# A one-element GpSimd memset after each gather in the two steady-state gather loops

A Trainium2 kernel in raw Bass, reviewed for correctness before it was run.

## The reference

~~~python
import numpy as np
import jax
import jax.numpy as jnp
def _softmax(x, axis=-1):
    return jax.nn.softmax(x, axis=axis)
def _gelu(x):
    return jax.nn.gelu(x, approximate=True)
def _silu(x):
    return jax.nn.silu(x)
def _sigmoid(x):
    return jax.nn.sigmoid(x)
def _layernorm(x, axis=-1, eps=1e-05):
    m = jnp.mean(x, axis=axis, keepdims=True)
    v = jnp.var(x, axis=axis, keepdims=True)
    return (x - m) / jnp.sqrt(v + eps)
def _scatter_add(tgt, idx, src, axis=0):
    return tgt.at[idx].add(src)
def _segment_sum(src, seg, n):
    return jax.ops.segment_sum(src, seg, n)
kernel_name = 'mk_gnn_preln_d2_gnn_r8_c01074'
def setup_inputs(seed: int=0):
    np.random.seed(seed)
    _w = jnp.asarray
    def _rec_inputs():
        import jax
        import jax.numpy as jnp
        _gk = jax.random.key(seed)
        x = -0.0005121 + 1.001 * jax.random.normal(jax.random.fold_in(_gk, 1), (12500, 64), jnp.float32)
        _s = jax.random.randint(jax.random.fold_in(_gk, 2), (100000,), 0, 12500, jnp.int32)
        _d = jax.random.randint(jax.random.fold_in(_gk, 3), (100000,), 0, 12500, jnp.int32)
        _loop = jnp.arange(12500, dtype=jnp.int32)
        src = jnp.concatenate([_s, _d, _loop])
        dst = jnp.concatenate([_d, _s, _loop])
        _o = jnp.argsort(dst, stable=True)
        src = src[_o]
        dst = dst[_o]
        edge_attr_8 = 0.000398945 + 1.00003 * jax.random.normal(jax.random.fold_in(_gk, 12), (212500, 8), jnp.float32)
        edge_type_16 = jax.random.randint(jax.random.fold_in(_gk, 14), (212500,), 0, 16, jnp.int32)
        return (x, src, dst, edge_attr_8, edge_type_16)
    x, src, dst, edge_attr_8, edge_type_16 = _rec_inputs()
    def _L0_gnn_setup():
        import jax, jax.numpy as jnp
        import numpy as np
        N_NODES = 6250
        N_EDGES = 100000
        D_IN = 64
        D_OUT = 64
        NUM_RELS = 16
        key = jax.random.key(seed)
        k1, k2, k3, k4, k5 = jax.random.split(key, 5)
        feat = jax.random.normal(k1, (N_NODES, D_IN), dtype=jnp.float32)
        weight = jax.random.normal(k2, (NUM_RELS, D_IN, D_OUT), dtype=jnp.float32) * 0.05
        src = jax.random.randint(k3, (N_EDGES,), 0, N_NODES, dtype=jnp.int32)
        dst = jax.random.randint(k4, (N_EDGES,), 0, N_NODES, dtype=jnp.int32)
        etypes = jax.random.randint(k5, (N_EDGES,), 0, NUM_RELS, dtype=jnp.int32)
        return {'feat': feat, 'weight': weight, 'src': src, 'dst': dst, 'etypes': etypes}
    _L0_gnn_all = _L0_gnn_setup()
    _L0_gnn_in = {k: v for k, v in _L0_gnn_all.items() if k in ('weight',)}
    del _L0_gnn_all
    def _L1_gnn_setup():
        import jax, jax.numpy as jnp
        import numpy as np
        N_NODES = 6250
        E_EDGES = 100000
        IN_F = 64
        OUT_F = 64
        EDGE_F = 8
        key = jax.random.key(seed)
        ks = jax.random.split(key, 6)
        x = jax.random.normal(ks[0], (N_NODES, IN_F), dtype=jnp.float32)
        edge_index = jax.random.randint(ks[1], (2, E_EDGES), 0, N_NODES, dtype=jnp.int64)
        edge_attr = jax.random.normal(ks[2], (E_EDGES, EDGE_F), dtype=jnp.float32)
        fan_in1 = 2 * IN_F + EDGE_F
        W1 = jax.random.normal(ks[3], (fan_in1, OUT_F), dtype=jnp.float32) / np.sqrt(fan_in1)
        b1 = jnp.zeros((OUT_F,), dtype=jnp.float32)
        W2 = jax.random.normal(ks[4], (OUT_F, OUT_F), dtype=jnp.float32) / np.sqrt(OUT_F)
        b2 = jnp.zeros((OUT_F,), dtype=jnp.float32)
        return {'x': x, 'edge_index': edge_index, 'edge_attr': edge_attr, 'W1': W1, 'b1': b1, 'W2': W2, 'b2': b2}
    _L1_gnn_all = _L1_gnn_setup()
    _L1_gnn_in = {k: v for k, v in _L1_gnn_all.items() if k in ('W1', 'b1', 'W2', 'b2')}
    del _L1_gnn_all
    return {'x': x, 'src': src, 'dst': dst, 'edge_attr_8': edge_attr_8, 'edge_type_16': edge_type_16, 'L0_gnn_weight': _L0_gnn_in['weight'], 'L1_gnn_W1': _L1_gnn_in['W1'], 'L1_gnn_b1': _L1_gnn_in['b1'], 'L1_gnn_W2': _L1_gnn_in['W2'], 'L1_gnn_b2': _L1_gnn_in['b2']}
def reference(x, src, dst, edge_attr_8, edge_type_16, L0_gnn_weight, L1_gnn_W1, L1_gnn_b1, L1_gnn_W2, L1_gnn_b2):
    import jax
    import jax.numpy as jnp
    def _L0_gnn_ref(feat, weight, src, dst, etypes):
        import jax, jax.numpy as jnp
        import numpy as np
        N_NODES = 6250
        N_EDGES = 100000
        D_IN = 64
        D_OUT = 64
        NUM_RELS = 16
        num_rels = weight.shape[0]
        h_src = feat[src]
        msg = jnp.zeros((h_src.shape[0], weight.shape[2]), dtype=feat.dtype)
        for r in range(num_rels):
            mask = etypes == r
            msg = msg + h_src * mask[:, None].astype(feat.dtype) @ weight[r]
        out = jax.ops.segment_sum(msg, dst, num_segments=feat.shape[0])
        return out
    def _L1_gnn_ref(x, edge_index, edge_attr, W1, b1, W2, b2):
        import jax, jax.numpy as jnp
        import numpy as np
        N_NODES = 6250
        E_EDGES = 100000
        IN_F = 64
        OUT_F = 64
        EDGE_F = 8
        src, dst = (edge_index[0], edge_index[1])
        msg_input = jnp.concatenate([x[src], x[dst], edge_attr], axis=1)
        h = jax.nn.relu(msg_input @ W1 + b1)
        msg = h @ W2 + b2
        out = jax.ops.segment_sum(msg, dst, num_segments=x.shape[0])
        return out
    edge_index = jnp.stack([src, dst])
    h = jnp.maximum(_layernorm(x, axis=-1), 0.0)
    x = x + _L0_gnn_ref(h, L0_gnn_weight, src, dst, edge_type_16)
    h = jnp.maximum(_layernorm(x, axis=-1), 0.0)
    x = x + _L1_gnn_ref(h, edge_index, edge_attr_8, L1_gnn_W1, L1_gnn_b1, L1_gnn_W2, L1_gnn_b2)
    return x
_drawn_inputs = setup_inputs
def setup_inputs(seed=0):
    import zlib
    import numpy as np
    out = dict(_drawn_inputs(seed))
    spreads = {'L1_gnn_b1': (0.0, 0.1), 'L1_gnn_b2': (0.0, 0.1)}
    factors = {}
    for name, (base, spread) in spreads.items():
        noise = np.random.default_rng([zlib.crc32(name.encode()), seed]).standard_normal(out[name].shape)
        drawn = base * np.exp(spread * noise) if base else spread * noise
        out[name] = jnp.asarray(drawn.astype(out[name].dtype))
    for name, factor in factors.items():
        out[name] = (out[name] * factor).astype(out[name].dtype)
    return out
~~~

## The kernel before

This version passed the check below.

Parts that the change does not touch are left out, as marked.

~~~python
import concourse.bass as bass
import concourse.mybir as mybir
from concourse.alu_op_type import AluOpType as ALU
from contextlib import ExitStack
def gnn_kernel(nc, x, src, dst, edge_attr, edge_type, rel_weight, w1, b1, w2, b2, out):
    fp32, i32 = mybir.dt.float32, mybir.dt.int32
    ACT = mybir.ActivationFunctionType
    X = mybir.AxisListType.X
    ENG = mybir.EngineType
    P = 128
    N, D = x.shape
    E, F = edge_attr.shape
    R = rel_weight.shape[0]
    T = 8
    GE = T * P
    G = -(-E // GE)
    LAST = E - GE
    DUP = GE * (G - 1) - LAST
    SKIP = DUP // P
    HG = G // 2
    U = 8
    V = 4
    B = 4
    NIT = G // U
    W0 = 16
    W1N = P
    C0 = R * W0
    W1 = P
    NP = G // 2
    T2 = T // 2
    Q = 2 * T2
    CP, CI = 120, 4
    CN = CP * CI
    NC = NIT - 1
    LP, LI = 125, 4
    LN0 = NC * CN
    NCOL = NC * CI + LI
    AC = 4
    NA = NC // AC + 2
    KA = D + 1
    ACCN = N + P
    BP = 125
    NT = E // P
    AHEAD = U
    EG = 6
    NWL = 2 + 4 + T + 4
    GB = G + B
    PG = 2
    NK = NA + EG // PG
    FAR = float(1 << 20)
    DONE = 2
    EVEN = (HG - 1) // 16 * 16
    IDS = 16 * 4
    assert PG * T == AC * CI and U - EG == PG and EG < U and G % U == 0 and G % 2 == 0 and LN0 + LP * LI == N and 0 < DUP and NC % AC == 1 and U == 8
    ctx = ExitStack()
    with ctx:
        def sb(name, shape, dt):
            return ctx.enter_context(nc.sbuf_tensor(name, shape, dt))
        def sem(name):
            return ctx.enter_context(nc.semaphore(name))
        def dram(name, shape, dt):
            return nc.dram_tensor(name, shape, dt, kind="Internal").ap()
        h_table = dram("h_table", (N, D), fp32)
        p_table = dram("p_table", (N, D), fp32)
        q_table = dram("q_table", (N + P, D), fp32)
        SROWS = P * (-(-(N + P) // P))
        sums0 = dram("sums0", (SROWS, KA), fp32)
        sums1 = dram("sums1", (SROWS, KA), fp32)
        acc = sb("acc", [P, ACCN], fp32)
        xs = sb("xs", [P, NCOL, D], fp32)
        src_tab = sb("src_tab", [P, G, T], i32)
        key0 = sb("key0", [P, G + 1, T], fp32)
        key1 = sb("key1", [P, GB, T], fp32)
        key_w = sb("key_w", [P, GB], fp32)
        head_rel = sb("head_rel", [HG, 2, T], fp32)
        head_f = sb("head_f", [HG, 2, P], fp32)
        base_row = sb("base_row", [1, G], i32)
        heads_i = sb("heads_i", [Q, NP, 2], i32)
        heads_f = sb("heads_f", [Q, NP, 2], fp32)
        key_p = sb("key_p", [P, NP, 2], fp32)
        place = sb("place", [P, 2, 2 * W1], fp32)
        nodes_t = sb("nodes_t", [P, 2 * D], fp32)
        spread = sb("spread", [Q, P], fp32)
        spread_first = sb("spread_first", [Q, P], fp32)
        slot_row_i = sb("slot_row_i", [1, P], i32)
        slot_row = sb("slot_row", [1, P], fp32)
        idx = sb("idx", [P, U, T], i32)
        rows = sb("rows", [P, U, T, D], fp32)
        onehot = sb("onehot", [P, 2, T, C0], fp32)
        slots = sb("slots", [P, 2, R, P], fp32)
        relus = sb("relus", [P, 2, T, KA], fp32)
        q_blk = sb("q_blk", [P, 2, T * D], fp32)
        z_blk = sb("z_blk", [P, T * D], fp32)
        z_slot = sb("z_slot", [P, U, KA], fp32)
        blocks = sb("blocks", [P, T], fp32)
        one_row = sb("one_row", [1, P], fp32)
        b1_row = sb("b1_row", [1, 2, 2, D], fp32)
        attr = sb("attr", [P, U, T * F], fp32)
        attr_t = sb("attr_t", [2 * T * F, U // 2, P], fp32)
        q_win = sb("q_win", [P, V, D], fp32)
        stage = sb("stage", [P, LP * LI], fp32)
        xc = sb("xc", [P, LI, D], fp32)
        sq = sb("sq", [P, LI, D], fp32)
        h = sb("h", [P, LI, D], fp32)
        h_t = sb("h_t", [P, LI // 2, LP], fp32)
        pq_out = sb("pq_out", [P, 2, LI, D], fp32)
        stat = sb("stat", [P, 4, LI], fp32)
        stat_a = sb("stat_a", [P, NK, 4, AC * CI], fp32)
        first_src = sb("first_src", [EG * T, P], i32)
        first_f = sb("first_f", [EG * T, P], fp32)
        ident = sb("ident", [P, P], fp32)
        iota_i = sb("iota_i", [P, C0], i32)
        iota_f = sb("iota_f", [P, C0], fp32)
        zero = sb("zero", [P, 1], fp32)
        ones = sb("ones", [P, 1], fp32)
        eps = sb("eps", [P, 1], fp32)
        zrows = sb("zrows", [P, D], fp32)
        w_types = sb("w_types", [P, R, 2 * D], fp32)
        w_attr = sb("w_attr", [2 * T * F, T, D], fp32)
        again = sb("again", [P, DUP], fp32)
        limit_i = sb("limit_i", [HG, 2], i32)
        limit = sb("limit", [HG, 2], fp32)
        w1ab = sb("w1ab", [P, 2, 2 * D], fp32)
        w2b = sb("w2b", [KA, D], fp32)
        extremes = sb("extremes", [P, 6], fp32)
        flag = sb("flag", [1, 1], i32)
        def edge_list(n, dt):
            v = acc[0:HG, n * 2 * GE:(n + 1) * 2 * GE]
            return (v.bitcast(i32) if dt == i32 else v).rearrange("g (a e) -> g a e", a=2)
        dst_i, src_i, typ_i = edge_list(0, i32), edge_list(1, i32), edge_list(2, i32)
        off0 = edge_list(3, i32)
        src_f, key0_g, key1_g = edge_list(1, fp32), edge_list(4, fp32), edge_list(2, fp32)
        flat_oh = onehot[:].rearrange("p a b c -> p (a b c)")
        of_group = flat_oh.rearrange("p (k u c) -> p k u c", k=4, u=U)
        oh1, oh1_t, placer, placer_t = (of_group[:, k] for k in range(4))
        relu_rows = relus[:].rearrange("p b t k -> p b (t k)")[:, :, 0:T * D]
        PW = AC * CI
        ring = lambda v, n: v[:, n * PW * D:(n + 1) * PW * D].rearrange("p (i d) -> p i d", d=D)
        xc_a = [ring(flat_oh, n) for n in range(4)] + [rows[:, EG:U].rearrange("p u t d -> p (u t) d")]
        XR = len(xc_a)
        sq_a = [ring(slots[:].rearrange("p b r s -> p (b r s)"), n) for n in range(2)]
        sq_first = relus[:, :, :, 0:D].rearrange("p b t d -> p (b t) d")
        presum = slots[:].rearrange("p b r s -> p b (r s)")
        s_row = slots[:].rearrange("p b r s -> p (b r s)")
        s_prod = s_row[:, 0:R * D].rearrange("p (r m) -> p r m", m=D)
        s_eq, s_tri, s_tmp = flat_oh[:, 0:P], flat_oh[:, P:2 * P], flat_oh[:, 2 * P:3 * P]
        s_gt = flat_oh[:, 3 * P:4 * P]
        s_msg = flat_oh[:, 4 * P:4 * P + KA]
        s_comb = flat_oh[:, 5 * P:5 * P + KA]
        s_dstf, s_typf = flat_oh[:, 6 * P:6 * P + 1], flat_oh[:, 6 * P + 1:6 * P + 2]
        s_dup, s_row_f = flat_oh[:, 6 * P + 2:6 * P + 3], flat_oh[:, 6 * P + 3:6 * P + 4]
        s_spare, s_tail = flat_oh[:, 6 * P + 4:6 * P + 5], flat_oh[:, 6 * P + 5:6 * P + 6]
        s_mask = flat_oh[:, 6 * P + 8:6 * P + 8 + R]
        s_attr = flat_oh[:, 7 * P:7 * P + T * F]
        s_back = flat_oh[:, 9 * P:9 * P + KA]
        s_pre = flat_oh[:, 10 * P:10 * P + D]
        s_spare_i = idx[:, 0, 4:5]
        s_src, s_dst, s_typ, s_out_i = idx[:, 0, 0:1], idx[:, 0, 1:2], idx[:, 0, 2:3], idx[:, 0, 3:4]
        s_q = q_win[:, 0, :]
        ps = ctx.enter_context(nc.psum_tensor("ps", [P, 8, 512], fp32))
        ps_all = ps[:].rearrange("p a b -> p (a b)")
        slot_ps = ps_all[:, 0:4 * 512].rearrange("p (b t c) -> p b t c", b=2, t=T2)
        nodes_ps = ps[:, 4, 0:2 * D]
        win_ps = ps[0:D, 5, 0:2 * W1]
        key_ps = ps[:, 7, 0:2 * NP]
        iota_ps = ps[:, 6, 0:C0]
        pre_ps = ps_all[:, 0:2 * 512].rearrange("p (b c) -> p b c", b=2)
        z_ps = ps[:, 2, :]
        turn_ps = ps[:, 3, :]
        q_ps = ps[:, 4, 0:D]
        zw_ps = ps[0:KA, 5, 0:W1N]
        attrt_ps = ps[:, 6, 0:P]
        class Nodes:
            def __init__(self, p, n, at, pq_at):
                self.p, self.n = p, n
                bank, pq_bank = ps[:, at, :], ps[:, pq_at, :]
                self.x = bank[0:p, 0:n * D].rearrange("p (i d) -> p i d", d=D)
                self.ht = bank[:, n * D:n * D + n // 2 * P].rearrange("k (i p) -> k i p", p=P)[:, :, 0:p]
                self.pq = pq_bank[0:p, 0:2 * n * D].rearrange("p (i m) -> p i m", m=2 * D)
                self.out = self.x
                self.stage = stage[:, 0:p * n].rearrange("k (p i) -> k i p", i=n)
        chunk_nodes, last_nodes = Nodes(CP, CI, 7, 7), Nodes(LP, LI, 0, 1)
        ids_in = [sem(f"ids_in_{k}") for k in range(3)]
        x_in = [sem(f"x_in_{k}") for k in range(NA)]
        weights_in = sem("weights_in")
        base_in = sem("base_in")
        consts_made = sem("consts_made")
        pool_chain = sem("pool_chain")
        dve_chain = sem("dve_chain")
        heads_spread = sem("heads_spread")
        weights_copied = sem("weights_copied")
        src_float = sem("src_float")
        offsets_made = sem("offsets_made")
        keys_made = sem("keys_made")
        bad_made = sem("bad_made")
        bad_summed = sem("bad_summed")
        flag_made = sem("flag_made")
        prep_turned = sem("prep_turned")
        prep_copied = sem("prep_copied")
        centered_a = sem("centered_a")
        squared_a = sem("squared_a")
        var_made_a = sem("var_made_a")
        std_made_a = sem("std_made_a")
        rstd_made_a = sem("rstd_made_a")
        first_in = sem("first_in")
        first_float = sem("first_float")
        first_turned = sem("first_turned")
        first_idx = sem("first_idx")
        zero_made = sem("zero_made")
        acc_cleared = sem("acc_cleared")
        h_made_a = sem("h_made_a")
        h_stored = [sem(f"h_stored_{b}") for b in range(XR)]
        blocks_cleared = sem("blocks_cleared")
        batch_in = [sem(f"batch_in_{k}") for k in range(U // B)]
        rows_in = [sem(f"rows_in_{u}") for u in range(U)]
        onehot0 = sem("onehot0")
        slots_summed = sem("slots_summed")
        slots_copied = sem("slots_copied")
        heads_in = sem("heads_in")
        heads_float = sem("heads_float")
        key_turned = sem("key_turned")
        key_copied = sem("key_copied")
        typed = sem("typed")
        nodes_copied = sem("nodes_copied")
        place_made = sem("place_made")
        placed = sem("placed")
        window_added = sem("window_added")
        layer0_summed = sem("layer0_summed")
        staged = sem("staged")
        turned = sem("turned")
        x_added = sem("x_added")
        x_added_sum = sem("x_added_sum")
        rstd_made = sem("rstd_made")
        centered = sem("centered")
        squared = sem("squared")
        var_made = sem("var_made")
        std_made = sem("std_made")
        h_made = sem("h_made")
        h_turned = sem("h_turned")
        ht_copied = sem("ht_copied")
        pq_made = sem("pq_made")
        pq_copied = sem("pq_copied")
        p_stored = sem("p_stored")
# ... lines 244 to 467 left out
            of_pairs = dst[0:(NP - 1) * 2 * GE].rearrange("(m q h e) -> q m h e", q=Q, h=2, e=P)[:, :, :, 0]
            for h in range(2):
                sp.dma_start(heads_i[:, 0:NP - 1, h], of_pairs[:, :, h], allow_slow_non_contiguous=True).then_inc(heads_in, 16)
            for b, first in ((0, (G - 2) * GE), (1, LAST)):
                sp.dma_start(heads_i[b * T2:(b + 1) * T2, NP - 1, :], dst[first:first + GE].rearrange("(q h e) -> q h e", h=2, e=P)[:, :, 0],
                             allow_slow_non_contiguous=True).then_inc(heads_in, 16)
            for k in range(NA):
                p, cols, rows_of = piece(k)
                sp.wait_ge(h_made_a, k + 1)
                sp.dma_start(rows_of(h_table), by_chunk(xc_a[k % XR][0:p, 0:cols.stop - cols.start, :], k)).then_inc(h_stored[k % XR], 16)
            sp.wait_ge(consts_made, 6)
            sp.dma_start(q_table[N:N + P, :], zrows[:]).then_inc(q_stored, 16)
            sp.sem_inc(p_stored, 16)
            def store_pq(c, nodes):
                wait_apart(sp, pq_copied, c + 2)
                for a, (table, stored) in enumerate(((p_table, p_stored), (q_table[0:N, :], q_stored))):
                    if a == 1 and nodes is last_nodes:
                        sp.wait_ge(pq_copied, c + 3)
                    sp.dma_start(node_rows(table, c), pq_out[0:nodes.p, a, 0:nodes.n, :]).then_inc(stored, 16)
            sp.wait_ge(flag_made, 1)
            fits = sp.value_load(flag[0:1, 0:1], min_val=0, max_val=1)
            with sp.If(fits > 0):
                def batch(it, k):
                    g = it * U + k * B
                    wait_apart(sp, slots_summed, 2 * (g + B))
                    sp.dma_start(idx[:, k * B:(k + 1) * B, :], src_tab[:, bass.ds(g, B), :]).then_inc(batch_in[k], 16)
                sp.wait_ge(prep_copied, 4)
                sp.wait_ge(weights_in, 16 * NWL)
                sp.dma_start(w_attr[T * F:2 * T * F], w_attr[0:T * F]).then_inc(weights_copied, 16)
                with sp.Fori(2, NIT) as it:
                    for k in range(U // B):
                        batch(it, k)
                    store_pq(it - 2, chunk_nodes)
                for k in range(U // B):
                    sp.wait_ge(slots_summed, 2 * (AHEAD + G - U + (k + 1) * B))
                    sp.dma_start(idx[:, k * B:(k + 1) * B, :], src_tab[:, k * B:(k + 1) * B, :]).then_inc(batch_in[k], 16)
                store_pq(NC - 1, chunk_nodes)
            with sp.Else():
                for u in range(EG):
                    sp.wait_ge(rows_in[u], 16 * T)
                scattered_loads(sp, 0)
                all_chunks(sp, store_pq)
            store_pq(NC, last_nodes)
            def store_out(c, nodes):
                wait_apart(sp, out_added, c + 2)
                cols = slice(NC * CI, NCOL) if nodes is last_nodes else bass.ds(c * CI, CI)
                sp.dma_start(node_rows(out, c), xs[0:nodes.p, cols, :]).then_inc(out_stored, 16)
            sp.wait_ge(base_in, IDS)
            sp.wait_ge(q_stored, 16 * (NC + 2))
            with sp.If(fits > 0):
                def attr_of(edges):
                    return edge_attr[edges, :].rearrange("(g t p) f -> p (g t) f", p=P, t=T)
                def attr_rows(a, b):
                    return attr[:, a:b, :].rearrange("p u (t f) -> p (u t) f", t=T)
                def load_attr(g, k):
                    sp.dma_start(attr_rows(k * B, (k + 1) * B), attr_of(bass.ds(g * GE, B * GE))).then_inc(attr_in[k], 16)
                def load_last_attr():
                    first, k = (G - B) * GE, U // B - 1
                    sp.dma_start(attr_rows(k * B, U - 1), attr_of(slice(first, first + (B - 1) * GE))).then_inc(tail_in, 16)
                    sp.wait_ge(tail_in, 16)
                    sp.dma_start(attr_rows(U - 1, U), attr_of(slice(LAST, E))).then_inc(attr_in[k], 16)
                def load_idx(g, k):
                    sp.dma_start(idx[:, k * B:(k + 1) * B, :], src_tab[:, bass.ds(g, B), :]).then_inc(batch_in[k], 16)
                def load_q(g, v):
                    _, bases = nc.values_load_multi_w_load_instructions(
                        base_row[0:1, bass.ds(g, 2)], engines=[ENG.SP], min_val=0, max_val=N - 1,
                        skip_runtime_bounds_check_because="dst holds nodes' numbers")
                    for b in range(2):
                        sp.dma_start(q_win[:, v + b, :], q_table[bass.ds(bases[b], P), :]).then_inc(q_in[v + b], 16)
                def pairs(it, ahead=2):
                    for u in range(1, U, 2):
                        g = it * U + u
                        if ahead or u < V:
                            wait_apart(sp, pre_added, AHEAD + g + 1)
                            load_q(g + V - 1, (u + V - 1) % V)
                        if u % B == B - 1 and (ahead or u < B):
                            k = u // B
                            if ahead:
                                load_idx((it + 1) * U + k * B, k)
                            if ahead == 1 and k == U // B - 1:
                                load_last_attr()
                            else:
                                load_attr((it + 1) * U + k * B if ahead else 0, k)
                for k in range(U // B):
                    load_attr(k * B, k)
                for v in range(0, V, 2):
                    load_q(v, v)
                pairs(0)
                with sp.Fori(1, NIT - 2) as it:
                    pairs(it)
                    store_out(it - 1, chunk_nodes)
                pairs(NIT - 2, ahead=1)
                store_out(NIT - 3, chunk_nodes)
                pairs(NIT - 1, ahead=0)
                store_out(NC - 1, chunk_nodes)
            with sp.Else():
                scattered_loads(sp, 1)
                all_chunks(sp, store_out)
            store_out(NC, last_nodes)
            sp.wait_ge(out_stored, 16 * (NC + 1))
        @block.gpsimd
        def _(pool):
            for v in (ident[:], again[:], spread[:], spread_first[:]):
                pool.memset(v, 0.0).then_inc(pool_chain, 1)
            pool.memset(blocks[:], 1.0).then_inc(pool_chain, 1)
            pool.wait_ge(pool_chain, 5)
            pool.affine_select(out=blocks[:], in_=blocks[:], compare_op=ALU.is_ge, fill=0.0, base=0,
                               pattern=[[-W0, T]], channel_multiplier=1).then_inc(pool_chain, 1)
            pool.affine_select(out=ident[:], in_=ident[:], compare_op=ALU.not_equal, fill=1.0, base=0,
                               pattern=[[-1, P]], channel_multiplier=1).then_inc(consts_made, 1)
            pool.iota(iota_i[:], pattern=[[1, C0]], base=0, channel_multiplier=0).then_inc(consts_made, 1)
            pool.wait_ge(pool_chain, 6)
            pool.affine_select(out=blocks[:], in_=blocks[:], compare_op=ALU.is_ge, fill=0.0, base=W0 - 1,
                               pattern=[[W0, T]], channel_multiplier=-1).then_inc(consts_made, 1)
            pool.memset(one_row[:], 1.0).then_inc(consts_made, 1)
            pool.memset(zrows[:], 0.0).then_inc(consts_made, 1)
            pool.affine_select(out=again[:], in_=again[:], compare_op=ALU.not_equal, fill=FAR, base=-(HG - 1),
                               pattern=[[0, DUP]], channel_multiplier=1).then_inc(consts_made, 1)
            pool.iota(limit_i[:], pattern=[[HG, 2]], base=-DONE, channel_multiplier=1).then_inc(consts_made, 1)
            by_head = lambda v: v.rearrange("q (h w) -> q h w", w=W0)
            pool.affine_select(out=by_head(spread[:]), in_=by_head(spread[:]), compare_op=ALU.not_equal, fill=1.0, base=0,
                               pattern=[[-1, Q], [0, W0]], channel_multiplier=1).then_inc(consts_made, 1)
            by_first = lambda v: v.rearrange("q (h w) -> q h w", h=2)
            pool.affine_select(out=by_first(spread_first[:]), in_=by_first(spread_first[:]), compare_op=ALU.not_equal, fill=-1.0, base=0,
                               pattern=[[-T2, 2], [0, P // 2]], channel_multiplier=1).then_inc(consts_made, 1)
            pool.iota(by_first(slot_row_i[:]), pattern=[[P, 2], [1, P // 2]], base=0, channel_multiplier=0).then_inc(consts_made, 1)
            pool.wait_ge(consts_made, 10)
            def gather(table, u, t, s, of=None):
                at = idx[:, u, t:t + 1] if of is None else src_tab[:, of, t:t + 1]
                pool.indirect_dma_start(rows[:, u, t, :], None, table,
                                        bass.IndirectOffsetOnAxis(ap=at, axis=0)).then_inc(s, 16)
            pool.wait_ge(first_idx, 1)
            for u in range(EG):
                for t in range(T):
                    gather(x, u, t, rows_in[u])
            pool.wait_ge(flag_made, 1)
            fits = pool.value_load(flag[0:1, 0:1], min_val=0, max_val=1)
            for b in range(XR):
                pool.wait_ge(h_stored[b], 16 * len(range(b, NA, XR)))
            with pool.If(fits > 0):
                pool.wait_ge(prep_copied, 4)
                for u in range(EG, U):
                    for t in range(T):
                        gather(h_table, u, t, rows_in[u], of=u)
                for u in range(U):
                    pool.wait_ge(slots_summed, 2 * (AHEAD + u + 1))
                    for t in range(T):
                        gather(h_table, u, t, rows_in[u], of=U + u)
                def turn_of_rows(it, last=False):
                    for u in range(U):
                        if u % B == 0:
                            wait_apart(pool, batch_in[u // B], 16 * (it - 1))
                        wait_apart(pool, slots_summed, 2 * AHEAD + 2 * (it * U + u - 1))
                        for t in range(SKIP if last and u == U - 1 else 0, T):
                            gather(h_table, u, t, rows_in[u])
                with pool.Fori(2, NIT - 1) as it:
                    turn_of_rows(it)
                turn_of_rows(NIT - 1, last=True)
            with pool.Else():
                pool.wait_ge(h_made_a, NK)
                scattered_gathers(pool, 0)
            with pool.If(fits > 0):
                def turn_of_groups(it, last=False):
                    for u in range(U):
                        if u == 0:
                            wait_apart(pool, p_stored, 16 * (NC + 2))
                        if u % B == 0:
                            wait_apart(pool, batch_in[u // B], 16 * (it + NIT - 1))
                        wait_apart(pool, pre_added, it * U + u + AHEAD - 1)
                        for j in range(SKIP if last and u == U - 1 else 0, T):
                            gather(p_table, u, j, rows_in[u])
                with pool.Fori(0, NIT - 1) as it:
                    turn_of_groups(it)
                turn_of_groups(NIT - 1, last=True)
            with pool.Else():
                pool.wait_ge(p_stored, 16 * (NC + 2))
                pool.wait_ge(q_stored, 16 * (NC + 2))
                scattered_gathers(pool, 1)
        @block.scalar
        def _(act):
            act.sem_inc(relu_made, AHEAD)
            act.sem_inc(pq_copied, 1)
            act.wait_ge(blocks_cleared, 2)
            loads = [(w_types[h * D:(h + 1) * D, :, h * D:(h + 1) * D], rel_weight.rearrange("r k m -> k r m")) for h in range(2)]
            loads += [(w1ab[half * D:(half + 1) * D, half, a * D:(a + 1) * D], w1[a * D:(a + 1) * D, :])
                      for half in range(2) for a in range(2)]
            loads += [(w_attr[j * F:(j + 1) * F, j, :], w1[2 * D:2 * D + F, :]) for j in range(T)]
            loads += [(b1_row[:, i, 1, :], b1.rearrange("(a m) -> a m", a=1)) for i in range(2)]
            loads += [(w2b[0:D, :], w2), (w2b[D:KA, :], b2.rearrange("(a m) -> a m", a=1))]
            assert len(loads) == NWL
            def load_weights(k):
                for to, v in loads[k * NWL // (NA - 1):(k + 1) * NWL // (NA - 1)]:
                    act.dma_start(to, v).then_inc(weights_in, 16)
            def copy_table(n):
                table, a, half = (src_tab, key0, key1)[n // 4], n // 2 % 2, n % 2
                act.wait_ge(prep_turned, n + 1)
                act.copy(table[:, a * HG:(a + 1) * HG, half * 4:half * 4 + 4].rearrange("p g t -> p t g"),
                         ps[:, n % 4, 0:4 * HG].rearrange("p (t g) -> p t g", g=HG)).then_inc(prep_copied, 1)
            def norm(k, first, end):
                if k < end:
                    p, n, _, xcv, sqv = normed(k)
                    act.wait_ge(centered_a, k + 1)
                    if k > NA:
                        act.wait_ge(var_made_a, k)
                    act.activation(sqv, xcv, ACT.Square).then_inc(squared_a, 1)
                if k > first:
                    p, n = normed(k - 1)[0:2]
                    act.wait_ge(var_made_a, k)
                    act.activation(stat_a[0:p, k - 1, 2, 0:n], stat_a[0:p, k - 1, 1, 0:n], ACT.Sqrt, bias=eps[0:p, :], scale=1.0 / D).then_inc(std_made_a, 1)
            for k in range(NA + 1):
                norm(k, 0, NA)
                if 1 <= k < NA:
                    load_weights(k - 1)
                if k == NA - 1:
                    act.wait_ge(ids_in[1], IDS)
                    act.copy(src_f, src_i).then_inc(src_float, 1)
            for n in range(4):
                copy_table(n)
            def clear(n):
                act.copy(acc[:, n * 2 * GE:(n + 1) * 2 * GE], zero[:].broadcast_to([P, 2 * GE])).then_inc(acc_cleared, 1)
            for n in range(4, 8):
                copy_table(n)
            for k in range(NA, NK + 1):
                norm(k, NA, NK)
                if k < NA + 2:
                    copy_table(8 + 2 * (k - NA))
                    copy_table(9 + 2 * (k - NA))
            act.wait_ge(prep_turned, 13)
            act.copy(key_w[:, 0:G], ps[:, 0, 0:G]).then_inc(prep_copied, 1)
            act.wait_ge(zero_made, 1)
            act.wait_ge(keys_made, 2)
            for n in (0, 1, 3, 5):
                clear(n)
            def stage_sums(c, nodes):
                act.wait_ge(turned, c + 1)
                act.copy(stage[0:D, 0:nodes.p * nodes.n],
                         acc[0:D, (slice(LN0, N) if nodes is last_nodes else bass.ds(c * CN, CN))]).then_inc(staged, 1)
            def square_rows(c, nodes):
                p, n = nodes.p, nodes.n
                act.wait_ge(centered, c + 1)
                act.activation(sq[0:p, 0:n], xc[0:p, 0:n], ACT.Square).then_inc(squared, 1)
            def take_root(c, nodes):
                p, n = nodes.p, nodes.n
                act.wait_ge(var_made, c + 1)
                act.activation(stat[0:p, 2, 0:n], stat[0:p, 1, 0:n], ACT.Sqrt, bias=eps[0:p, :], scale=1.0 / D).then_inc(std_made, 1)
            def copy_ht(c, nodes):
                p, n = nodes.p, nodes.n
                act.wait_ge(h_turned, c + 2)
                act.wait_ge(pq_made, c + 1)
                act.copy(h_t[:, 0:n // 2, 0:p], nodes.ht).then_inc(ht_copied, 1)
            def copy_pq(c, nodes):
                p = nodes.p
                act.wait_ge(p_stored, 16 * (c + 1))
                act.wait_ge(q_stored, 16 * (c + 1))
                act.wait_ge(pq_made, c + 2)
                out, of = pq_out[0:p].rearrange("p a i d -> p i a d"), nodes.pq.rearrange("p i (a d) -> p i a d", a=2)
                if nodes is last_nodes:
                    for a in range(2):
                        act.copy(out[:, :, a], of[:, :, a]).then_inc(pq_copied, 1)
                else:
                    act.copy(out, of).then_inc(pq_copied, 1)
            def chunk_pq(c, nodes):
                for part in (stage_sums, square_rows, take_root, copy_ht, copy_pq):
                    part(c, nodes)
            act.wait_ge(flag_made, 1)
            fits = act.value_load(flag[0:1, 0:1], min_val=0, max_val=1)
            with act.If(fits > 0):
                def group(it, u):
                    g = it * U + u
                    m = it * (U // 2) + u // 2
                    if u % 2 == 0:
                        act.wait_ge(typed, AHEAD + m - 1)
                    for half in range(2):
                        act.wait_ge(slots_summed, 2 * AHEAD + 2 * g + half + 1)
                        t = slice(half * T2 // 2, (half + 1) * T2 // 2)
                        to = slots[:, u // 2 % 2].rearrange("p r (b t w) -> p b t r w", b=2, t=T2)[:, u % 2, t]
                        act.copy(to, slot_ps[:, u % 2, t, :].rearrange("p t (r w) -> p t r w", w=W0)).then_inc(slots_copied, 1)
                def copy_nodes(m):
                    act.wait_ge(typed, AHEAD + m + 1)
                    act.copy(nodes_t[:], nodes_ps).then_inc(nodes_copied, 1)
                act.wait_ge(key_turned, 1)
                act.copy(key_p[:].rearrange("p m h -> p (m h)"), key_ps).then_inc(key_copied, 1)
                for u in range(U):
                    group(0, u)
                    if u % 2 == 0 and u >= 2:
                        copy_nodes(u // 2 - 1)
                def turn_of_groups(it, last=False):
                    for u in range(U):
                        group(it, u)
                        if u % 2 == 0:
                            copy_nodes(it * (U // 2) + u // 2 - 1)
                        if u == 4:
                            act.wait_ge(window_added, AHEAD + it * U + DONE)
                            stage_sums(it - 1, chunk_nodes)
                        if u == 5:
                            square_rows(it - 1, chunk_nodes)
                        if u == 6:
                            take_root(it - 1, chunk_nodes)
                        if u == 7 and not last:
                            copy_ht(it - 1, chunk_nodes)
                            copy_pq(it - 1, chunk_nodes)
                with act.Fori(1, NIT - 1) as it:
                    turn_of_groups(it)
                turn_of_groups(NIT - 1, last=True)
                copy_nodes(NP - 1)
                copy_ht(NC - 1, chunk_nodes)
                act.wait_ge(layer0_summed, 1)
                for part in (stage_sums, square_rows, take_root):
                    part(NC, last_nodes)
                copy_pq(NC - 1, chunk_nodes)
                for part in (copy_ht, copy_pq):
                    part(NC, last_nodes)
            with act.Else():
                scattered_copies(act, 0)
                act.wait_ge(layer0_summed, 1)
                all_chunks(act, chunk_pq)
                chunk_pq(NC, last_nodes)
            def chunk_out(c, nodes):
                act.wait_ge(out_made, c + 1)
                act.copy(stage[0:KA, 0:nodes.p * nodes.n],
                         acc[0:KA, (slice(LN0, N) if nodes is last_nodes else bass.ds(c * CN, CN))]).then_inc(out_staged, 1)
            with act.If(fits > 0):
                def copy_attr(it, u):
                    act.wait_ge(group_turned, AHEAD + it * (U // 2) + u // 2 + 1)
                    act.copy(attr_t[:, u // 2, :], attrt_ps).then_inc(turn_copied, 1)
                def copy_onehots(to, n, k):
                    act.wait_ge(onehots_turned, n)
# ... lines 795 to 1295 left out
_INS = ['x', 'src', 'dst', 'edge_attr_8', 'edge_type_16', 'L0_gnn_weight', 'L1_gnn_W1', 'L1_gnn_b1', 'L1_gnn_W2', 'L1_gnn_b2']
def kernel(**inputs):
# ... lines 1298 to 1303 left out
    for name in _INS:
        a = _np.ascontiguousarray(inputs[name])
        arrays[f"in_{name}_dram"] = a
        args.append(nc.dram_tensor(f"in_{name}_dram", a.shape, _mybir.dt.from_np(a.dtype), kind="ExternalInput").ap())
    shape = inputs["x"].shape
    args.append(nc.dram_tensor("out_0_dram", shape, _mybir.dt.float32, kind="ExternalOutput").ap())
# ... lines 1310 to 1313 left out
~~~

## The change

The Pool queue issues long runs of indirect gathers, eight per group of 1024 edges, first from `h_table` and then from `p_table`. The change puts a tiny Pool instruction, a memset of a one-element SBUF tensor named `spacer`, after every gather in `turn_of_rows` and `turn_of_groups`. This breaks up the back-to-back descriptor work. The gathers, their indices and their semaphores stay as they were, so the results should not change.

~~~diff
--- before.py
+++ after.py
@@ -84,8 +84,9 @@
         spread_first = sb("spread_first", [Q, P], fp32)
         slot_row_i = sb("slot_row_i", [1, P], i32)
         slot_row = sb("slot_row", [1, P], fp32)
         idx = sb("idx", [P, U, T], i32)
+        spacer = sb("spacer", [1, 1], fp32)
         rows = sb("rows", [P, U, T, D], fp32)
         onehot = sb("onehot", [P, 2, T, C0], fp32)
         slots = sb("slots", [P, 2, R, P], fp32)
         relus = sb("relus", [P, 2, T, KA], fp32)
@@ -619,8 +620,9 @@
                             wait_apart(pool, batch_in[u // B], 16 * (it - 1))
                         wait_apart(pool, slots_summed, 2 * AHEAD + 2 * (it * U + u - 1))
                         for t in range(SKIP if last and u == U - 1 else 0, T):
                             gather(h_table, u, t, rows_in[u])
+                            pool.memset(spacer[:], 0.0)
                 with pool.Fori(2, NIT - 1) as it:
                     turn_of_rows(it)
                 turn_of_rows(NIT - 1, last=True)
             with pool.Else():
@@ -635,8 +637,9 @@
                             wait_apart(pool, batch_in[u // B], 16 * (it + NIT - 1))
                         wait_apart(pool, pre_added, it * U + u + AHEAD - 1)
                         for j in range(SKIP if last and u == U - 1 else 0, T):
                             gather(p_table, u, j, rows_in[u])
+                            pool.memset(spacer[:], 0.0)
                 with pool.Fori(0, NIT - 1) as it:
                     turn_of_groups(it)
                 turn_of_groups(NIT - 1, last=True)
             with pool.Else():
~~~

## The check

The check is the build for the chip, then a run in the instruction-level simulator with its race detector on. The run must end, and the outputs must be finite and agree with the reference within bounds. The ways it can end:

A. it passes
B. a data race: two accesses to the same memory (SBUF, PSUM or DRAM) that nothing orders, a PSUM bank conflict among them
C. a semaphore race: a wait that different increments can meet, or an increment or clear that is not ordered with a wait and can change what the wait sees
D. deadlock or hang: instructions wait on each other for ever, whether the build finds the cycle, the simulator stops, or the run times out
E. NaN or inf turns up in an output or on the way
F. wrong values: finite, but they differ from the reference by more than the check allows
G. a read of memory that was never written or still holds another tile's data, or an access out of bounds
H. the build refuses the kernel: no space, an operand or instruction that the hardware rules do not allow, or a check of the builder such as low-precision accumulation
I. the chip stops the program with an error

## The review, before the run

**The new writes to `spacer`.** This is the only new memory traffic. `pool.memset(spacer[:], 0.0)` carries no `then_inc`, and no instruction in the diff or the visible code reads `spacer`. That leaves only write against write, always on Pool and always on partition 0.
- `turn_of_rows` runs 23 full trips of 64 gathers, then a last trip of 61, because SKIP = 492 // 128 = 3. That makes 1533 memsets.
- `turn_of_groups` runs 25 trips of 64, then 61, which makes 1661.
- No semaphore separates consecutive writes.

The Trainium skill's GPSIMD Engine Reference says a Q7 core begins its share of the next instruction once it finishes its share of the current one. The stated hazard is reading partitions that a different core wrote. `spacer[0, 0]` always belongs to core 0, and nothing reads it. These writes therefore land in program order, and every one of them writes zero.

A detector that demands a completion wait between any two overlapping accesses of one engine would still report this. The kernel's own `pool.wait_ge(pool_chain, 5)` and `pool.wait_ge(pool_chain, 6)` do not settle it. They guard in-place `affine_select` calls, which are read-after-write. This is the place that deserves the least trust.

**Semaphore counts.** The memset increments nothing and waits on nothing. `rows_in[u]` still gets 16 per gather: 128 per full group, and 80 for the last group, where t runs from 3 to 7. The waits on `batch_in`, `slots_summed`, `p_stored` and `pre_added` keep their values and their places ahead of each group's first gather. Safe.

**Deadlock.** A memset with no wait cannot close a cycle. It takes Pool time and may contend with VectorE for the shared port, but that only delays work. Safe.

**Buffers in flight.** The reuse of `rows[:, u]` was ordered by `wait_apart(pool, slots_summed, ...)` and `wait_apart(pool, pre_added, ...)`. Neither line moved. Later issue of gathers cannot overtake a reader, and consumers still wait on `rows_in`. Safe.

**Space.** The listed SBUF tensors sum to about 204,000 bytes per partition. The largest are `acc` at 50,512, `xs` at 26,624, and `rows`, `onehot` and `slots` at 16,384 each. The skill's SBUF page gives about 208 KiB usable, which is 212,992 bytes. One more fp32 fits even if it is padded to 32 bytes or more.

**Alignment.** `spacer` sits between `idx` and `rows`, so later tensors may shift. The shift is a multiple of four bytes, and `zero`, `ones`, `eps` and `flag` are already that small. fp32 and int32 operands stay aligned. Safe.

**Operand legality.** A Pool memset of an SBUF fp32 tensor on one partition already occurs as `pool.memset(one_row[:], 1.0)`. `spacer` is not in PSUM. Safe.

**Scope and control flow.** `spacer` is allocated through `ctx` with the other tensors and lives for the whole kernel. The new instructions sit in the `fits > 0` branches; the fallback paths are untouched. The gathers before the loops have no spacer, and nothing needs one there. The loop bodies grow by 64 instructions, which affects time only.

**Uninitialised reads and numerics.** `spacer` is written and never read. No arithmetic operand changes, so NaN or a value difference has no route in.

The suspicions about counts, space, lifetimes and values are closed. What remains is how strictly unsynchronised write-after-write within one engine is judged. The hardware account favours ordered same-core writes.

A 0.57, B 0.36, C 0.01, D 0.01, E 0.005, F 0.01, G 0.005, H 0.02, I 0.01

Forecast: A.

## The result

The version failed with a data race.

~~~text
RaceCondition: Single-core race (core 0)
WRITE(spacer) without proper synchronization with prior op WRITE(spacer) which is Pool instruction #151, but this WRITE is only synchronized with Pool instructions through #21.
Prior Instruction I-1183 :  PL Memset out=[dt.float32@spacer_set:[[1, 1], [1, 1]]] mode=Const constant=0 
Current Instruction I-1187 :  PL Memset out=[dt.float32@spacer_set:[[1, 1], [1, 1]]] mode=Const constant=0 
~~~

## The repair

A later version passed the same check. Against the failing version:

~~~diff
--- before.py
+++ after.py
@@ -79,19 +79,19 @@
         heads_f = sb("heads_f", [Q, NP, 2], fp32)
         key_p = sb("key_p", [P, NP, 2], fp32)
         place = sb("place", [P, 2, 2 * W1], fp32)
         nodes_t = sb("nodes_t", [P, 2 * D], fp32)
         spread = sb("spread", [Q, P], fp32)
         spread_first = sb("spread_first", [Q, P], fp32)
         slot_row_i = sb("slot_row_i", [1, P], i32)
         slot_row = sb("slot_row", [1, P], fp32)
         idx = sb("idx", [P, U, T], i32)
-        spacer = sb("spacer", [1, 1], fp32)
+        spacer = sb("spacer", [1, T], fp32)
         rows = sb("rows", [P, U, T, D], fp32)
         onehot = sb("onehot", [P, 2, T, C0], fp32)
         slots = sb("slots", [P, 2, R, P], fp32)
         relus = sb("relus", [P, 2, T, KA], fp32)
         q_blk = sb("q_blk", [P, 2, T * D], fp32)
         z_blk = sb("z_blk", [P, T * D], fp32)
         z_slot = sb("z_slot", [P, U, KA], fp32)
         blocks = sb("blocks", [P, T], fp32)
         one_row = sb("one_row", [1, P], fp32)
@@ -208,18 +208,19 @@
         first_turned = sem("first_turned")
         first_idx = sem("first_idx")
         zero_made = sem("zero_made")
         acc_cleared = sem("acc_cleared")
         h_made_a = sem("h_made_a")
         h_stored = [sem(f"h_stored_{b}") for b in range(XR)]
         blocks_cleared = sem("blocks_cleared")
         batch_in = [sem(f"batch_in_{k}") for k in range(U // B)]
         rows_in = [sem(f"rows_in_{u}") for u in range(U)]
+        spaced = sem("spaced")
         onehot0 = sem("onehot0")
         slots_summed = sem("slots_summed")
         slots_copied = sem("slots_copied")
         heads_in = sem("heads_in")
         heads_float = sem("heads_float")
         key_turned = sem("key_turned")
         key_copied = sem("key_copied")
         typed = sem("typed")
         nodes_copied = sem("nodes_copied")
@@ -608,43 +609,46 @@
             with pool.If(fits > 0):
                 pool.wait_ge(prep_copied, 4)
                 for u in range(EG, U):
                     for t in range(T):
                         gather(h_table, u, t, rows_in[u], of=u)
                 for u in range(U):
                     pool.wait_ge(slots_summed, 2 * (AHEAD + u + 1))
                     for t in range(T):
                         gather(h_table, u, t, rows_in[u], of=U + u)
+                pool.sem_inc(spaced, T)
                 def turn_of_rows(it, last=False):
                     for u in range(U):
+                        wait_apart(pool, spaced, T * ((it - 2) * U + u + 1))
                         if u % B == 0:
                             wait_apart(pool, batch_in[u // B], 16 * (it - 1))
                         wait_apart(pool, slots_summed, 2 * AHEAD + 2 * (it * U + u - 1))
                         for t in range(SKIP if last and u == U - 1 else 0, T):
                             gather(h_table, u, t, rows_in[u])
-                            pool.memset(spacer[:], 0.0)
+                            pool.memset(spacer[:, t:t + 1], 0.0).then_inc(spaced, 1)
                 with pool.Fori(2, NIT - 1) as it:
                     turn_of_rows(it)
                 turn_of_rows(NIT - 1, last=True)
             with pool.Else():
                 pool.wait_ge(h_made_a, NK)
                 scattered_gathers(pool, 0)
             with pool.If(fits > 0):
                 def turn_of_groups(it, last=False):
                     for u in range(U):
+                        wait_apart(pool, spaced, T * ((NIT - 2 + it) * U + u + 1) - SKIP)
                         if u == 0:
                             wait_apart(pool, p_stored, 16 * (NC + 2))
                         if u % B == 0:
                             wait_apart(pool, batch_in[u // B], 16 * (it + NIT - 1))
                         wait_apart(pool, pre_added, it * U + u + AHEAD - 1)
                         for j in range(SKIP if last and u == U - 1 else 0, T):
                             gather(p_table, u, j, rows_in[u])
-                            pool.memset(spacer[:], 0.0)
+                            pool.memset(spacer[:, j:j + 1], 0.0).then_inc(spaced, 1)
                 with pool.Fori(0, NIT - 1) as it:
                     turn_of_groups(it)
                 turn_of_groups(NIT - 1, last=True)
             with pool.Else():
                 pool.wait_ge(p_stored, 16 * (NC + 2))
                 pool.wait_ge(q_stored, 16 * (NC + 2))
                 scattered_gathers(pool, 1)
         @block.scalar
         def _(act):
~~~

## Which parts matter

Each of these was run through the same check:

- the repair without its part at lines 88 to 88 (from `spacer = sb("spacer", [1, 1], fp32)`) of the failing version: was refused by the build ("IndexError: slice (Some(1), Some(2), None) for dimension 1 is out of range [0, 1] for [1, 1] /   line 1317, in kernel: gnn_kernel(nc, *args) /   line 570, in gnn_kernel: @block.gpsimd")
- only the part of the repair at lines 88 to 88 (from `spacer = sb("spacer", [1, 1], fp32)`) of the failing version: failed with a data race, as before
- only the part of the repair at lines 217 to 217 (from `onehot0 = sem("onehot0")`) of the failing version: failed with a data race, as before
- the repair without its part at lines 617 to 619 (from `def turn_of_rows(it, last=False):`) of the failing version: failed with a data race, as before
- the repair without its part at lines 624 to 624 (from `pool.memset(spacer[:], 0.0)`) of the failing version: failed with a data race, as before
- the repair without its part at lines 634 to 634 (from `if u == 0:`) of the failing version: failed with a data race, as before

## Why

The fault is the bare `pool.memset(spacer[:], 0.0)`, which the change adds after every gather in `turn_of_rows` and `turn_of_groups`. Each one writes the same single element. None increments a semaphore, and no wait in the printed Pool code establishes that an earlier one has finished. The waits already in those loops, on `batch_in`, `slots_summed`, `p_stored` and `pre_added`, count other work.

The numbers in the message can be counted out.
- The last visible wait that counts Pool's own compute instructions is `pool.wait_ge(consts_made, 10)`. Its tenth increment comes from the `slot_row_i` iota, the sixteenth memset, `affine_select` or iota in the Pool block.
- From there the `fits > 0` path issues 6·8 = 48 gathers, then 2·8 = 16, then 8·8 = 64. The loop then issues one gather and one memset. That is 130 instructions.
- The message says "Pool instruction #151" against "only synchronized with Pool instructions through #21", a distance of 130.

So #21 fits that iota. The prior write fits the memset after gather t = 0 of group u = 0 in trip it = 2, and the current write the one after t = 1. This takes gathers as counted and waits and the `value_load` as not counted. The five numbers below the sixteen visible instructions are not explained by the printed code.

The repair has three working pieces.
- `spacer = sb("spacer", [1, T], fp32)` with `spacer[:, t:t + 1]` gives each of a group's memsets its own element, so writes within a group no longer overlap.
- `.then_inc(spaced, 1)` makes each completion observable.
- A wait on `spaced` at the top of each group covers every memset of all earlier groups.

The counts are exact. G = 208 and NIT = 26. The semaphore is primed with T = 8, and before rows group n it can reach 8 + 8n, which equals the wait `T * ((it - 2) * U + u + 1)`. The rows loop has 24·8 = 192 groups and SKIP = 3 missing memsets, so it ends at 8 + 1533 = 1541. The first wait of the groups loop is 8·193 − 3 = 1541, and its last is 8·400 − 3 = 3197 = 1541 + 207·8. Each wait therefore asks for full completion, and no later increment can satisfy it early.

The runs of parts agree.
- Without the wider tensor, the build refuses the slice at column 1.
- Widening alone, or declaring the semaphore alone, leaves the race.
- Without the rows wait and its priming, or without the groups wait, the columns are reused across groups unordered, and the race returns.
- Without the changed rows memset, the full-tensor writes overlap again.

The repair supplies real ordering and does not hide the writes from the checker. No run isolates the `sem_inc` from the rows wait, or the changed memset in `turn_of_groups`. The definition of `wait_apart` is not printed. Giving each memset an increment and waiting before the next one should also order them, at one wait per gather; not run.

## On a chip

Probably only the checker objects: every one of these writes puts zero in the same element, and nothing reads `spacer`, since the change that introduced it adds no reader. That rests on the code; the GPSIMD Engine Reference adds that one partition belongs to one core, which takes the next instruction after its share of the last, but no chip run is shown.

## The review in hindsight

The review found the exact place, stated the cause as its main doubt, gave B 0.36, and still chose A. The step that went wrong is "These writes therefore land in program order". It answered whether the chip would keep the order, while the check includes a race detector that asks whether a wait orders the two writes. By the review's own statement the memset "carries no `then_inc`", and no wait in those loops establishes that it has finished.

It was right that the kernel's own waits do not settle the question, saying the `pool_chain` waits "guard in-place `affine_select` calls, which are read-after-write". They are still a hint, because those calls also rewrite bytes that an earlier Pool instruction wrote: `blocks` is written by a memset and then by two `affine_select` calls, with a `pool_chain` wait before each. In every visible overlap of Pool's own compute writes before the change, a wait stands between them. In the printed code the new memsets were the first without one.

The other closures, on counts, space, alignment and `rows` reuse, are not contradicted by the run.

## What to carry to other kernels

When a filler instruction is added to a loop, treat its scratch output like any other buffer: check that two writes to the same bytes from one engine other than TensorE have a completion increment and a wait, or an explicit drain, between them, even if the value is constant and nobody reads it. Program order on Pool did not satisfy the race detector here. Separate elements within a group plus one counted wait per group passed the check here; check that count over shortened last groups, as the `- SKIP` term does.
